# A change to a kernel

A Trainium2 kernel in raw Bass. Each change is traced through the code before it is run; then its result is given, and at the end why.

## The kernel

This version passes the check below. Parts that the changes do not touch are left out, as marked.

~~~python
from contextlib import ExitStack
import numpy as np
import concourse.bass as bass
from concourse import mybir
F32 = mybir.dt.float32
F32R = mybir.dt.float32r
I32 = mybir.dt.int32
ALU = mybir.AluOpType
# ... lines 9 to 14 stand in the diff
        self.n, self.k, self.r, self.least = n, k, r, least
    def past(self, depth):
        if isinstance(self.n, int):
            return self.n >= depth
        assert self.least >= depth
        return True
def pipeline(eng, total, lag, ring, step, between=None, loop=True, peeled=1):
    def at(s, r, k, least):
        def turn(d):
            if isinstance(s, int):
                n = s - d
                return Turn(n, n % ring, n // ring, n) if 0 <= n < total else None
            return Turn(s - d, (k - d) % ring, r + (k - d) // ring, least - d)
        return turn
    for s in range(peeled * ring if loop else total):
        step(at(s, 0, s % ring, s))
        if between and s == 0:
            between()
    if loop:
        with eng.Fori(peeled, total // ring) as r:
            for k in range(ring):
                step(at(r * ring + k, r, k, peeled * ring + k))
# ... lines 37 to 48 stand in the diff
    NT = B * S // P
    G = 4
    NG = NT // G
    GT = G * P
    BG = GT // S
    TB = S // P
    HEADS = 16
    HD = D // HEADS
    E, _, F = gate_w.shape
    FC = [P, P, F - 2 * P]
# ... lines 59 to 64 stand in the diff
    EPS = 1e-5
    assert D == P and len(FC) == 3 and 0 < FC[2] <= P and TILES % 8 == 0
    with ExitStack() as ctx:
        def sb(name, shape, dt=F32):
            return ctx.enter_context(nc.sbuf_tensor(name, shape, dt))
        def sem(name):
            return ctx.enter_context(nc.semaphore(name))
        acc = sb("acc", [P, NT, D])
        rec = sb("rec", [P, NT, REC])
        xT = sb("xT", [P, NT * P])
        W = sb("W", [P, E + 1, WCOLS], F32R)
        stage = sb("stage", [P, 2, GU + NC * P])
        split = sb("split", [P, 8192], F32R)
        work = sb("work", [P, 8392])
        ident = sb("ident", [P, P])
        head_rows = sb("head_rows", [P, HEADS])
        head_block = sb("head_block", [P, HEADS, HD])
        before = sb("before", [P, P])
# ... lines 83 to 86 left out
        router_sb = sb("router_sb", [P, E])
        rbias = sb("rbias", [P, E])
        bpb = sb("bpb", [P, D])
        cw = sb("cw", [P, 3])
        cb = sb("cb", [P, 1])
        pad = sb("pad", [P, REC])
# ... lines 93 to 98 stand in the diff
        tile_no = sb("tile_no", [P, TILES])
        mv = sb("mv", [P, NT, 2])
        small = sb("small", [P, 14, NT])
        cols = sb("cols", [P, 6, E])
# ... lines 103 to 109 stand in the diff
                n = int(np.prod(shape))
                v = base[:, at[0]:at[0] + n]
                at[0] += n
# ... lines 113 to 118 left out
        qT = take(2, GT)
# ... lines 120 to 129 left out
        L = take(NT, E)
        ex = take(NT, E)
        first = take(NT, E)
        second = take(NT, E)
        chosen = take(NT, E)
        L2 = take(NT, E)
        tmp = take(NT, E)
        upto = take(E, NT)
# ... lines 138 to 144 stand in the diff
        y_s = take(G, D)
        take = area(work)
        FP = NC * P
# ... lines 148 to 150 left out
        y_buf = take(4, D)
        xs = stage[:, :, :].rearrange("p a b -> p (a b)")[:, 0:8 * REC].rearrange("p (t w) -> p t w", w=REC)
        take = area(split)
        xh_s = take(2, GT)
        xl_s = take(2, GT)
# ... lines 156 to 158 left out
        xh_e = take(2, D)
# ... lines 160 to 165 left out
        def w_down(e):
            return W[:, e, 2 * GU:WCOLS].rearrange("p (c w) -> p c w", c=NC)
        PS = ctx.enter_context(nc.psum_tensor("PS", [P, 8, 512], F32))
        kv_psum = PS[:, 1:3, :].rearrange("p b (t w) -> p (b t) w", w=2 * D)
        consts_in = sem("consts_in")
        x_in = [sem(f"x_in{j}") for j in range(NG)]
        pool_const = sem("pool_const")
        masks_ready = sem("masks_ready")
        pad_ready = sem("pad_ready")
        slots_cleared = sem("slots_cleared")
# ... lines 176 to 181 stand in the diff
        xn_ready = sem("xn_ready")
# ... lines 183 to 192 stand in the diff
        counts_mm = sem("counts_mm")
        routed = sem("routed")
        tiles_ready = sem("tiles_ready")
        spread = sem("spread")
# ... lines 197 to 217 left out
        sh_xh = sem("sh_xh")
        sh_xl = sem("sh_xl")
        sh_gu_mm = sem("sh_gu_mm")
# ... lines 221 to 224 left out
        sh_y_mm = sem("sh_y_mm")
        sh_y_act = sem("sh_y_act")
        sh_step = sem("sh_step")
        sh_added = sem("sh_added")
        h_clear = sem("h_clear")
        xs_in = [sem(f"xs_in{j}") for j in range(2)]
        ex_xT_mm = sem("ex_xT_mm")
        ex_xh = sem("ex_xh")
        ex_xl = sem("ex_xl")
        ex_gu_mm = sem("ex_gu_mm")
# ... lines 235 to 241 left out
        meta_step = sem("meta_step")
        meta_ready = sem("meta_ready")
        ex_y = sem("ex_y")
        sends = sem("sends")
        sp_loads = sem("sp_loads")
        act_holds = sem("act_holds")
        y_sent = [sem(f"y_sent{j}") for j in range(4)]
        pair_in = [sem(f"pair_in{j}") for j in range(4)]
        fin_step = sem("fin_step")
        fin_ready = sem("fin_ready")
# ... lines 252 to 256 left out
        N_CONST = 8
        @block.sync
        def _(sp):
            for g in range(NG):
                sp.dma_start(acc[:, G * g:G * g + G, :], x_rows[:, G * g:G * g + G, :]).then_inc(x_in[g], 16)
            def load_weights(gate, up, down, k):
                sp.dma_start(stage[:, k, 0:F], gate).then_inc(stage_in[k], 16)
                sp.dma_start(stage[:, k, F:GU], up).then_inc(stage_in[k], 16)
                d = stage[:, k, GU:].rearrange("p (c w) -> p c w", c=NC)
                sp.dma_start(d[:, 0:2, :], down[0:2 * P, :].rearrange("(c p) w -> p c w", p=P)).then_inc(stage_in[k], 16)
                sp.dma_start(d[0:FC[2], 2, :], down[2 * P:F, :]).then_inc(stage_in[k], 16)
            sp.wait_ge(stage_clear, 1)
            load_weights(sh_gate_w, sh_up_w, sh_down_w, 0)
            load_weights(gate_w[0], up_w[0], down_w[0], 1)
            sp.wait_ge(pad_ready, 1)
            sp.dma_start(slot_rows, pad[:, :].unsqueeze(1).to_broadcast([P, TILES, REC])).then_inc(slots_cleared, 16)
            for e in range(1, E):
                sp.wait_ge(w_split, e)
                load_weights(gate_w[e], up_w[e], down_w[e], (e + 1) % 2)
            sp.wait_ge(w_split, E + 1)
            sp.wait_ge(spread, 16 * 2 * NT)
            def xs_load(turn):
                t = turn(0)
                if t.past(2):
                    sp.wait_ge(ex_xT_mm, 4 * t.n - 4)
                    sp.sem_inc(sp_loads, 1)
                    sp.wait_ge(meta_ready, t.n - 1)
                    sp.sem_inc(sp_loads, 1)
                sp.dma_start(xs[:, 4 * t.k:4 * t.k + 4, :],
                             slot_rows[:, bass.ds(t.n * 4, 4), :]).then_inc(xs_in[t.k], 16)
            pipeline(sp, TILES // 4, 0, 2, xs_load)
            for j in range(4):
                sp.wait_ge(y_sent[j], 16 * TILES // 4)
            pair = pair_out.rearrange("(t p) d -> p t d", p=P)
            Q = NT // 4
# ... lines 292 to 298 stand in the diff
                sp.dma_start(out_rows[:, j * Q:(j + 1) * Q, :], acc[:, j * Q:(j + 1) * Q, :]).then_inc(stored, 16)
            sp.wait_ge(stored, 64)
        @block.gpsimd
        def _(pool):
            c = Chain(pool, pool_const)
            pool.memset(stage[:, :, GU + 2 * P:], 0.0).then_inc(stage_clear, 1)
# ... lines 305 to 314 stand in the diff
                                      base=0, pattern=[[-HD, HEADS]], channel_multiplier=1))
            c.link(pool.affine_select(out=head_rows[:, :], in_=head_rows[:, :], compare_op=ALU.is_ge, fill=0.0,
                                      base=HD - 1, pattern=[[HD, HEADS]], channel_multiplier=-1))
            pool.tensor_copy(head_block[:, :, :], head_rows[:, :].unsqueeze(2).to_broadcast([P, HEADS, HD]))
            c.link(pool.memset(before[:, :], 1.0))
            c.link(pool.affine_select(out=before[:, :], in_=before[:, :], compare_op=ALU.is_gt, fill=0.0,
                                      base=0, pattern=[[1, P]], channel_multiplier=-1))
            c.link(pool.memset(same_expert[:, :, :], 1.0))
# ... lines 323 to 359 stand in the diff
            pe.wait_ge(consts_in, 16 * N_CONST)
            def norm_step(turn):
                if t := turn(0):
                    pe.wait_ge(xn_ready, t.n + 1)
# ... lines 364 to 384 stand in the diff
                nc.tensor.matmul(PS[:, 6, 0:NT * E], before[:, :], m, start=True, stop=True)
                nc.tensor.matmul(PS[:, 6, NT * E:2 * NT * E], ones[:, :], m, start=True, stop=True).then_inc(counts_mm, 1)
            def attention_step(turn):
# ... lines 388 to 426 left out
                if t := turn(2):
                    pe.wait_ge(at_ready, t.n + 1)
                    if t.past(1):
                        pe.wait_ge(proj_added, t.n)
                    for j in range(G):
                        m = nc.tensor.matmul(PS[:, 7, j * D:(j + 1) * D], atT[:, t.k, j * P:(j + 1) * P], wp_sb[:, :],
# ... lines 433 to 439 stand in the diff
                nc.tensor.matmul(out_ap, lh, rl, start=False, stop=False)
                return nc.tensor.matmul(out_ap, ll, rh, start=False, stop=True)
            def shared_step(turn):
                gu, y = turn(1), turn(2)
                for c in range(NC):
                    if gu:
                        par = (gu.k + c) % 2
                        if c == 0:
                            pe.wait_ge(sh_xl, gu.n + 1)
                        if gu.past(1) or c >= 2:
                            pe.wait_ge(sh_h, gu.n * NC + c - 1)
                        for which in range(2):
                            a = which * F + c * P
                            m = products(PS[0:FC[c], 2 * which + par, :],
# ... lines 454 to 463 stand in the diff
                        m.then_inc(sh_y_mm, 1)
            def down(out_ap, wd, hidden):
                for c in range(NC):
                    nc.tensor.matmul(out_ap, hidden(c, 0), wd[0:FC[c], c, :], start=(c == 0), stop=False)
                    m = nc.tensor.matmul(out_ap[:, 0:D], hidden(c, 1), wd[0:FC[c], c, 0:P],
                                         start=False, stop=(c == NC - 1))
# ... lines 470 to 475 stand in the diff
                    tile_expert[0:1, bass.ds(first, 4)], engines=(mybir.EngineType.PE,), min_val=0, max_val=E - 1,
                    skip_runtime_bounds_check_because="a count of seven comparisons")[1])
            known = {}
            def expert_step(turn):
                if t := turn(1):
                    if t.k == 7:
# ... lines 482 to 487 stand in the diff
                        pe.wait_ge(ex_h, t.n - 1)
                    p = t.k % 2
                    g, u = PS[:, p, 0:F], PS[:, 2 + p, 0:F]
                    nc.tensor.matmul(g, xh_e[:, p, :], w[:, 0:F], start=True, stop=False)
                    nc.tensor.matmul(g, xh_e[:, p, :], w[:, GU:GU + F], start=False, stop=False)
                    nc.tensor.matmul(u, xh_e[:, p, :], w[:, F:GU], start=True, stop=False)
# ... lines 494 to 505 stand in the diff
                        pe.wait_ge(ex_hl, t.n - 1)
                    p = t.k % 2
                    for c in range(NC):
                        m = nc.tensor.transpose(PS[:, 4 + p, c * P:(c + 1) * P], h_e[:, p, c * P:(c + 1) * P], ident[:, :])
                    m.then_inc(ex_hT_mm, 1)
                if t := turn(3):
                    wd = W[:, bass.ds(known[t.k], 1), 2 * GU:WCOLS].rearrange("p e (c w) -> p (e c) w", c=NC)
                    pe.wait_ge(ex_hl, t.n + 1)
                    if t.past(1):
                        pe.wait_ge(ex_y, t.n)
# ... lines 516 to 520 left out
        def _(act):
            for dst, src in ((wq_sb, wqT), (wkv_sb, wkvT), (wp_sb, wpT), (cw, conv_w), (router_sb, router_w)):
                act.dma_start(dst[:, :], src).then_inc(consts_in, 16)
# ... lines 524 to 543 stand in the diff
                    if t.past(2):
                        act.wait_ge(num_mm, t.n - 1)
                    nc.scalar.activation(qT[:, t.k, :], PS[:, 0, :], ACT.Relu, scale=-1.0).then_inc(act_step, 1)
                    act.wait_ge(act_step, 2 * t.n + 1)
                    nc.scalar.activation(qT[:, t.k, :], qT[:, t.k, :], ACT.Exp, scale=-1.0).then_inc(q_act, 1)
# ... lines 549 to 553 left out
                    nc.scalar.copy(vb[:, t.k * G:(t.k + 1) * G, 0:D], kv_psum[:, :, D:2 * D]).then_inc(v_act, 1)
                    act.wait_ge(act_step, 2 * t.n + 2)
                    nc.scalar.activation(kk, kk, ACT.Exp, scale=-1.0).then_inc(k_act, 1)
                if t := turn(0):
                    act.dma_start(xr[:, t.k, :], xT[:, bass.ds(t.n * GT, GT)]).then_inc(xr_in[t.k], 16)
                if t := turn(1):
                    if t.past(2):
                        act.wait_ge(at_ready, t.n - 1)
                        act.sem_inc(act_holds, 1)
                    nc.scalar.activation(loc[:, t.k, :], xT[:, bass.ds(t.n * GT, GT)], ACT.Identity,
                                         bias=cb[:, 0:1], scale=cw[:, 1:2]).then_inc(loc_act, 1)
# ... lines 565 to 578 stand in the diff
                        act.wait_ge(sh_gu_mm, m + 1)
# ... lines 580 to 612 stand in the diff
                    if t.past(2):
                        act.wait_ge(ex_y_mm, t.n - 1)
                    nc.scalar.copy(hh_e[:, p, :], PS[:, 4 + p, 0:FP]).then_inc(ex_hh, 1)
                if t := turn(3):
                    p = t.k % 2
                    act.wait_ge(ex_y_mm, t.n + 1)
                    act.wait_ge(meta_ready, 2 * t.r + t.k // 4 + 1)
                    if t.past(2):
                        act.wait_ge(ex_y, t.n - 1)
                    nc.scalar.activation(y_half[:, p, :], PS[:, 7, P:2 * P], ACT.Copy,
                                         scale=wslot[:, t.k:t.k + 1]).then_inc(ex_y_act, 1)
            pipeline(act, TILES, 3, 8, expert_step)
        @block.vector
        def _(dve):
# ... lines 627 to 636 left out
            veps, std, r, t1, t2, rstd = (small[:, i, :] for i in range(6))
            c.link(V.tensor_scalar(veps, mv[:, :, 1], EPS, None, ALU.add))
            assert c.n == NORM_VAR
            dve.wait_ge(std_ready, 1)
            c.link(V.reciprocal(r, std))
            c.link(V.tensor_tensor(t1, r, r, ALU.mult))
# ... lines 643 to 660 stand in the diff
            c.link(V.tensor_tensor(L, PS[:, 4, 0:NT * E].rearrange("p (t e) -> p t e", e=E), by_expert(rbias[:, :]), ALU.add))
            c.link(V.tensor_reduce(m1, L, AX.X, ALU.max))
# ... lines 663 to 684 stand in the diff
            c.link(V.tensor_tensor(w2, p2, t2, ALU.mult))
            c.link(V.tensor_tensor(t1, i1, i2, ALU.is_lt))
# ... lines 687 to 696 stand in the diff
            c.link(V.tensor_tensor_scan(upto.rearrange(flat), same_expert[:, :, :].rearrange(flat),
                                        totals.rearrange(flat), 0.0, ALU.mult, ALU.add))
            n_tiles, ends, base = cols[:, 0, :], cols[:, 1, :], cols[:, 2, :]
# ... lines 700 to 708 left out
            c.link(V.tensor_tensor(pos, PS[:, 6, 0:NT * E].rearrange("p (t e) -> p t e", e=E),
                                   upto.rearrange("p e t -> p t e"), ALU.add))
            c.link(V.tensor_tensor(pos, pos, chosen, ALU.mult))
# ... lines 712 to 727 stand in the diff
            def attention_step(turn):
                if t := turn(1):
# ... lines 730 to 732 left out
                    V.scalar_tensor_tensor(l3[:, :, 1:S], x3[:, :, 0:S - 1], cw[:, 0:1], l3[:, :, 1:S],
                                           ALU.mult, ALU.add).then_inc(conv_step, 1)
                    dve.wait_ge(conv_step, t.n + 1)
                    V.scalar_tensor_tensor(l3[:, :, 0:S - 1], x3[:, :, 1:S], cw[:, 2:3], l3[:, :, 0:S - 1],
                                           ALU.mult, ALU.add).then_inc(loc_ready, 1)
                if t := turn(0):
                    dve.wait_ge(q_act, t.n + 1)
                    V.scalar_tensor_tensor(qT[:, t.k, :], PS[:, 0, :], 0.0, qT[:, t.k, :],
                                           ALU.max, ALU.add).then_inc(q_ready, 1)
                if t := turn(1):
# ... lines 743 to 749 left out
                    V.tensor_tensor(km[:, :, D:D + HEADS], st[:, :, D:D + 1].to_broadcast([P, BG, HEADS]),
                                    head_rows[:, :].unsqueeze(1).to_broadcast([P, BG, HEADS]), ALU.mult).then_inc(kvm_ready, 1)
                if t := turn(2):
# ... lines 753 to 756 left out
                    V.tensor_tensor(atT[:, t.k, :], PS[:, 6, :], loc[:, t.k, :], ALU.add).then_inc(at_ready, 1)
                if t := turn(0):
                    dve.wait_ge(k_act, t.n + 1)
                    kk = kb[:, t.k * G:(t.k + 1) * G, :]
                    V.scalar_tensor_tensor(kk, kv_psum[:, :, 0:D], 0.0, kk, ALU.max, ALU.add).then_inc(k_ready, 1)
                if t := turn(1):
# ... lines 763 to 767 left out
                    V.reciprocal(rden, den).then_inc(num_step, 1)
# ... lines 769 to 777 left out
                if t := turn(2):
                    dve.wait_ge(proj_mm, t.n + 1)
# ... lines 780 to 791 stand in the diff
                        dve.wait_ge(sh_silu, m + 1)
# ... lines 793 to 832 stand in the diff
                    p = t.k % 2
                    V.tensor_tensor(xl_e[:, p, :], PS[:, 6, 0:P], xh_e[:, p, :].bitcast(F32),
                                    ALU.subtract).then_inc(ex_xl, 1)
                if t := turn(1):
# ... lines 837 to 840 left out
                    V.tensor_tensor(h_e[:, p, 0:F], PS[:, 2 + p, 0:F], silu_e[:, p, :], ALU.mult).then_inc(ex_h, 1)
                if t := turn(2):
                    p = t.k % 2
                    dve.wait_ge(ex_hh, t.n + 1)
                    V.tensor_tensor(hl_e[:, p, :], PS[:, 4 + p, 0:FP], hh_e[:, p, :].bitcast(F32),
# ... lines 846 to 853 stand in the diff
                    V.scalar_tensor_tensor(y_buf[:, t.k % 4, :], PS[:, 7, 0:P],
                                           wslot[:, t.k:t.k + 1], y_half[:, p, :], ALU.mult, ALU.add).then_inc(ex_y, 1)
            pipeline(dve, TILES, 3, 8, expert_step)
            Q = NT // 4
            for j in range(4):
                dve.wait_ge(pair_in[j], 32)
                a = acc[:, j * Q:(j + 1) * Q, :]
# ... lines 861 to 867 stand in the diff
def kernel(**inputs):
    import concourse.bacc as bacc
# ... lines 870 to 872 left out
    def dram(name, a):
        a = np.ascontiguousarray(a)
        arrays[name] = a
        return nc.dram_tensor(name, a.shape, mybir.dt.from_np(a.dtype), kind="ExternalInput").ap()
# ... lines 877 to 884 left out
    slots = nc.dram_tensor("slots", (n_slots, d + 4), F32, kind="Internal").ap()
    pair_out = nc.dram_tensor("pair_out", (2 * tokens + n_slots, d), F32, kind="Internal").ap()
# ... lines 887 to 889 left out
~~~

## The check

Each version is built for the chip and then run in the instruction-level simulator with its race detector on. The run must end, and the outputs must be finite and agree with the reference within bounds. A version can fail by a data race, a semaphore race, a deadlock, NaN or inf, wrong values, a read of memory that it has not written, or a refusal by the build. The simulator fills memory that was never written with NaN and refuses most reads of bytes that still belong to an earlier tile.

## Change 1, to the kernel above

~~~diff
--- before.py
+++ after.py
@@ -9,6 +9,7 @@
 ACT = mybir.ActivationFunctionType
 AX = mybir.AxisListType
 P = 128
+BY_ACT = [0, 1, 4, 5]
 NORM_VAR = 3
 class Turn:
     def __init__(self, n, k, r, least):
@@ -37,12 +38,14 @@
     for s in range(total, total + lag):
         step(at(s, 0, s % ring, s))
 class Chain:
-    def __init__(self, eng, sem, start=0):
-        self.eng, self.sem, self.n = eng, sem, start
+    def __init__(self, eng, sem, start=0, hold=None):
+        self.eng, self.sem, self.n, self.hold = eng, sem, start, hold
     def link(self, ins):
         self.n = self.n + 1
         ins.then_inc(self.sem, 1)
         self.eng.wait_ge(self.sem, self.n)
+        if self.hold is not None:
+            self.eng.sem_inc(self.hold, 1)
 def build(nc, x, wqT, wkvT, wpT, bp, conv_w, conv_b, router_w, router_b,
           gate_w, up_w, down_w, sh_gate_w, sh_up_w, sh_down_w, out, slots, pair_out):
     B, S, D = x.shape
@@ -59,6 +62,7 @@
     NC = len(FC)
     TILES = NT * 2 + E
     REC = D + 4
+    LOW, ROW, HIGH = slice(0, 2 + D), slice(2, 2 + D), slice(2, REC)
     GU = 2 * F
     WCOLS = 2 * GU + NC * 2 * P
     TOK = NT * P
@@ -93,6 +97,8 @@
         slot_id = sb("slot_id", [P, TILES])
         same_expert = sb("same_expert", [P, E, NT])
         expert_id = sb("expert_id", [P, E])
+        expert_id_up = sb("expert_id_up", [P, E])
+        tile_ends = sb("tile_ends", [P, 2, TILES])
         tile_expert = sb("tile_expert", [P, TILES], I32)
         slot_lo = sb("slot_lo", [P, NT], I32)
         slot_hi = sb("slot_hi", [P, NT], I32)
@@ -103,7 +109,7 @@
         counts_i = sb("counts_i", [P, 2, E], I32)
         dest = sb("dest", [P, 8], I32)
         wslot = sb("wslot", [P, 8])
-        meta = sb("meta", [P, 6, 4])
+        meta = sb("meta", [P, 4, 4])
         def area(base):
             at = [0]
             def take(*shape):
@@ -138,7 +144,6 @@
         pos = first
         totals = second.rearrange("p t e -> p (t e)").rearrange("p (e t) -> p e t", e=E)
         stats = work[:, routing_at:routing_at + NT * 6].rearrange("p (t s) -> p t s", s=6)
-        lgT = qT[0:E, :, :]
         take = area(work)
         silu_s = take(2, GT)
         h_s = take(2, GT)
@@ -176,6 +181,7 @@
         stage_in = [sem(f"stage_in{j}") for j in range(2)]
         stage_clear = sem("stage_clear")
         w_high = sem("w_high")
+        w_high_act = sem("w_high_act")
         w_split = sem("w_split")
         ln_step = sem("ln_step")
         std_ready = sem("std_ready")
@@ -183,10 +189,9 @@
         bias_added = sem("bias_added")
         xT_mm = sem("xT_mm")
         xT_out = sem("xT_out")
-        lg_mm = sem("lg_mm")
-        lg_out = sem("lg_out")
         logits_mm = sem("logits_mm")
         rt_step = sem("rt_step")
+        tile_step = sem("tile_step")
         shifted = sem("shifted")
         exp_ready = sem("exp_ready")
         chosen_ready = sem("chosen_ready")
@@ -292,7 +297,7 @@
             for j in range(4):
                 sp.dma_start(xT[:, j * Q * P:(j + 1) * Q * P].rearrange("p (t d) -> p t d", d=D),
                              pair[:, j * Q:(j + 1) * Q, :]).then_inc(pair_in[j], 16)
-                sp.dma_start(rec[:, j * Q:(j + 1) * Q, 0:D],
+                sp.dma_start(rec[:, j * Q:(j + 1) * Q, ROW],
                              pair[:, NT + j * Q:NT + (j + 1) * Q, :]).then_inc(pair_in[j], 16)
             for j in range(4):
                 sp.wait_ge(fin_ready, j + 1)
@@ -305,10 +310,11 @@
             c.link(pool.memset(ident[:, :], 0.0))
             c.link(pool.affine_select(out=ident[:, :], in_=ident[:, :], compare_op=ALU.not_equal, fill=1.0,
                                       base=0, pattern=[[-1, P]], channel_multiplier=1))
-            c.link(pool.memset(pad[:, 0:D], 0.0))
-            c.link(pool.memset(pad[:, D:D + 1], float(2 * TOK)))
-            c.link(pool.memset(pad[:, D + 1:D + 2], -1.0))
-            pool.memset(pad[:, D + 2:REC], 0.0).then_inc(pad_ready, 1)
+            c.link(pool.memset(pad[:, ROW], 0.0))
+            for i in (0, REC - 2):
+                c.link(pool.memset(pad[:, i:i + 1], float(TOK)))
+                c.link(pool.memset(pad[:, i + 1:i + 2], 0.0))
+            pool.sem_inc(pad_ready, 1)
             pool.memset(ones[:, :], 1.0)
             c.link(pool.memset(head_rows[:, :], 1.0))
             c.link(pool.affine_select(out=head_rows[:, :], in_=head_rows[:, :], compare_op=ALU.is_ge, fill=0.0,
@@ -323,37 +329,69 @@
             pool.memset(same_expert[:, :, 0:1], 0.0)
             exact = {"allow_small_or_imprecise_dtypes": True}
             pool.iota(expert_id[:, :], [[1, E]], base=0, channel_multiplier=0, **exact)
+            pool.iota(expert_id_up[:, :], [[1, E]], base=E, channel_multiplier=0, **exact)
             pool.iota(tile_no[:, :], [[1, TILES]], base=0, channel_multiplier=0, **exact)
             pool.iota(slot_id[:, :], [[P, TILES]], base=0, channel_multiplier=1, **exact)
             pool.memset(vb[:, :, D:D + 1], 1.0)
-            pool.iota(rec[:, :, D], [[P, NT]], base=0, channel_multiplier=1, **exact).then_inc(masks_ready, 1)
+            pool.iota(rec[:, :, 0], [[P, NT]], base=-TOK, channel_multiplier=1, **exact)
+            pool.iota(rec[:, :, REC - 2], [[P, NT]], base=0, channel_multiplier=1, **exact).then_inc(masks_ready, 1)
+            by_pool = 0
             for n in range(E + 1):
+                if n == 4:
+                    pool.wait_ge(consts_in, 16 * N_CONST)
+                    pool.wait_ge(xn_ready, NG)
+                    pool.tensor_tensor(acc[:, :, :], acc[:, :, :], bpb[:, :].unsqueeze(1).to_broadcast([P, NT, D]),
+                                       ALU.add).then_inc(bias_added, 1)
                 k, e = n % 2, (n - 1) % (E + 1)
                 pool.wait_ge(stage_in[k], 64 * (n // 2 + 1))
                 d, d_in = w_down(e), stage[:, k, GU:].rearrange("p (c w) -> p c w", c=NC)
-                pool.tensor_copy(W[:, e, 0:GU], stage[:, k, 0:GU])
-                pool.tensor_copy(d[:, :, 0:P], d_in).then_inc(w_high, 1)
-                pool.wait_ge(w_high, n + 1)
+                if n in BY_ACT:
+                    pool.wait_ge(w_high_act, BY_ACT.index(n) + 1)
+                else:
+                    pool.tensor_copy(W[:, e, 0:GU], stage[:, k, 0:GU])
+                    pool.tensor_copy(d[:, :, 0:P], d_in).then_inc(w_high, 1)
+                    by_pool += 1
+                    pool.wait_ge(w_high, by_pool)
                 pool.tensor_tensor(W[:, e, GU:2 * GU], stage[:, k, 0:GU], W[:, e, 0:GU].bitcast(F32), ALU.subtract)
                 pool.tensor_tensor(d[:, :, P:2 * P], d_in, d[:, :, 0:P].bitcast(F32), ALU.subtract).then_inc(w_split, 1)
-            pool.wait_ge(consts_in, 16 * N_CONST)
-            pool.wait_ge(xn_ready, NG)
-            pool.tensor_tensor(acc[:, :, :], acc[:, :, :], bpb[:, :].unsqueeze(1).to_broadcast([P, NT, D]),
-                               ALU.add).then_inc(bias_added, 1)
             pool.wait_ge(routed, 1)
             pool.wait_ge(slots_cleared, 16)
             for t in range(NT):
-                for at in (slot_lo, slot_hi):
-                    pool.indirect_dma_start(out=slots, out_offset=bass.IndirectOffsetOnAxis(ap=at[:, t:t + 1], axis=0),
-                                            in_=rec[:, t, :], in_offset=None).then_inc(spread, 16)
-            def send(turn):
-                t = turn(0)
-                pool.wait_ge(ex_y, t.n + 1)
-                pool.sem_inc(sends, 1)
-                pool.indirect_dma_start(out=pair_out,
-                                        out_offset=bass.IndirectOffsetOnAxis(ap=dest[:, t.k:t.k + 1], axis=0),
-                                        in_=y_buf[:, t.k % 4, :], in_offset=None).then_inc(y_sent[t.k % 4], 16)
-            pipeline(pool, TILES, 0, 8, send)
+                for at, part in ((slot_lo, LOW), (slot_hi, HIGH)):
+                    pool.indirect_dma_start(out=slots.rearrange("n (a b) -> (n a) b", b=2), out_offset=bass.IndirectOffsetOnAxis(ap=at[:, t:t + 1], axis=0),
+                                            in_=rec[:, t, part], in_offset=None).then_inc(spread, 16)
+            def slot_data(t):
+                pool.wait_ge(xs_in[t.k], 16 * (t.r + 1))
+                if t.past(2):
+                    for j in range(4):
+                        pool.wait_ge(y_sent[j], 16 * (t.n - 1))
+                        pool.sem_inc(sends, 1)
+                c = Chain(pool, meta_step, t.n * 4, hold=sends)
+                four = slice(4 * t.k, 4 * t.k + 4)
+                m4 = xs[:, four, :]
+                place, none = meta[:, 2 * t.k, :], meta[:, 2 * t.k + 1, :]
+                pool.tensor_tensor(wslot[:, four], m4[:, :, 1], m4[:, :, REC - 1], ALU.add)
+                c.link(pool.tensor_tensor(place, m4[:, :, 0], m4[:, :, REC - 2], ALU.add))
+                c.link(pool.tensor_single_scalar(none, place, float(2 * TOK), ALU.is_ge))
+                c.link(pool.tensor_tensor(none, none, slot_id[:, bass.ds(t.n * 4, 4)], ALU.mult))
+                c.link(pool.tensor_tensor(place, place, none, ALU.add))
+                pool.tensor_copy(dest[:, four], place).then_inc(meta_ready, 1)
+            def send_step(turn):
+                ahead, t = turn(0), turn(1)
+                if t:
+                    pool.wait_ge(meta_ready, t.n + 1)
+                    pool.sem_inc(sends, 1)
+                for j in range(4):
+                    if ahead and j == 2:
+                        slot_data(ahead)
+                    if t:
+                        pool.wait_ge(ex_y, 4 * t.n + j + 1)
+                        pool.sem_inc(sends, 1)
+                        k = 4 * t.k + j
+                        pool.indirect_dma_start(out=pair_out,
+                                                out_offset=bass.IndirectOffsetOnAxis(ap=dest[:, k:k + 1], axis=0),
+                                                in_=y_buf[:, j, :], in_offset=None).then_inc(y_sent[j], 16)
+            pipeline(pool, TILES // 4, 1, 2, send_step)
         @block.tensor
         def _(pe):
             pe.wait_ge(masks_ready, 1)
@@ -364,21 +402,15 @@
                     if t.past(2):
                         pe.wait_ge(xT_out, t.n - 1)
                     for j in range(G):
-                        m = nc.tensor.transpose(PS[:, t.k, j * P:(j + 1) * P], rec[:, t.n * G + j, 0:D], ident[:, :])
+                        m = nc.tensor.transpose(PS[:, t.k, j * P:(j + 1) * P], rec[:, t.n * G + j, ROW], ident[:, :])
                     m.then_inc(xT_mm, 1)
                 if t := turn(1):
                     pe.wait_ge(xT_out, t.n + 1)
-                    if t.past(2):
-                        pe.wait_ge(lg_out, t.n - 1)
-                    nc.tensor.matmul(PS[0:E, 2 + t.k, :], router_sb[:, :], xT[:, bass.ds(t.n * GT, GT)],
-                                     start=True, stop=True).then_inc(lg_mm, 1)
-                if t := turn(2):
-                    pe.wait_ge(lg_out, t.n + 1)
-                    for j in range(G):
-                        m = nc.tensor.matmul(PS[:, 4, bass.ds((t.n * G + j) * E, E)], lgT[:, t.k, j * P:(j + 1) * P],
-                                             ident[0:E, 0:E], start=True, stop=True)
+                    for j in range(t.n * G, t.n * G + G):
+                        m = nc.tensor.matmul(PS[:, 4, j * E:(j + 1) * E], xT[:, j * P:(j + 1) * P], router_sb[:, :],
+                                             start=True, stop=True)
                     m.then_inc(logits_mm, 1)
-            pipeline(pe, NG, 2, 2, norm_step, loop=False)
+            pipeline(pe, NG, 1, 2, norm_step, loop=False)
             def count_tokens():
                 pe.wait_ge(chosen_ready, 1)
                 m = chosen.rearrange("p t e -> p (t e)")
@@ -433,7 +465,7 @@
                                              start=True, stop=True)
                     m.then_inc(proj_mm, 1)
             pipeline(pe, NG, 2, 2, attention_step, between=count_tokens, peeled=2)
-            pe.wait_ge(w_split, E + 1)
+            pe.wait_ge(w_split, 1)
             def products(out_ap, left, right):
                 (lh, ll), (rh, rl) = left, right
                 nc.tensor.matmul(out_ap, lh, rh, start=True, stop=False)
@@ -454,10 +486,10 @@
                                          (W[:, E, a:a + FC[c]], W[:, E, GU + a:GU + a + FC[c]]),
                                          (xh_s[:, gu.k, :], xl_s[:, gu.k, :]))
                         m.then_inc(sh_gu_mm, 1)
-                    if c == 1 and y:
+                    if c == NC - 1 and y:
                         pe.wait_ge(sh_hl, y.n * NC + NC)
-                        if y.past(1):
-                            pe.wait_ge(sh_added, y.n)
+                        if y.past(2):
+                            pe.wait_ge(sh_added, y.n - 1)
                         for j in range(G):
                             m = down(PS[:, 4 + 2 * y.k + j // 2, (j % 2) * 2 * P:(j % 2 + 1) * 2 * P], w_down(E),
                                      lambda c, h, j=j: (hh_s, hl_s)[h][0:FC[c], y.k * NC + c, j * P:(j + 1) * P])
@@ -470,6 +502,7 @@
                 return m
             pipeline(pe, NG, 2, 2, shared_step, peeled=2)
             pe.wait_ge(tiles_ready, 1)
+            pe.wait_ge(w_split, E + 1)
             pe.wait_ge(h_clear, 1)
             def experts_of(first):
                 return list(nc.values_load_multi_w_load_instructions(
@@ -482,6 +515,13 @@
                         known.update(enumerate(experts_of(t.n - 3), 4))
                     if t.k % 4 == 0:
                         known.update(enumerate(experts_of(t.n), t.k))
+                if t := turn(0):
+                    pe.wait_ge(xs_in[t.k // 4], 16 * (t.r + 1))
+                    if t.past(1):
+                        pe.wait_ge(ex_xl, t.n)
+                    nc.tensor.transpose(PS[:, 6, 0:P], xs[:, t.k, ROW],
+                                        ident[:, :]).then_inc(ex_xT_mm, 1)
+                if t := turn(1):
                     w = W[:, bass.ds(known[t.k], 1), 0:2 * GU].rearrange("p e w -> p (e w)")
                     pe.wait_ge(ex_xl, t.n + 1)
                     if t.past(2):
@@ -494,12 +534,6 @@
                     nc.tensor.matmul(u, xh_e[:, p, :], w[:, GU + F:2 * GU], start=False, stop=False)
                     nc.tensor.matmul(g, xl_e[:, p, :], w[:, 0:F], start=False, stop=True)
                     nc.tensor.matmul(u, xl_e[:, p, :], w[:, F:GU], start=False, stop=True).then_inc(ex_gu_mm, 1)
-                if t := turn(0):
-                    pe.wait_ge(xs_in[t.k // 4], 16 * (t.r + 1))
-                    if t.past(1):
-                        pe.wait_ge(ex_xl, t.n)
-                    nc.tensor.transpose(PS[:, 6, 0:P], xs[:, t.k, 0:D],
-                                        ident[:, :]).then_inc(ex_xT_mm, 1)
                 if t := turn(2):
                     pe.wait_ge(ex_h, t.n + 1)
                     if t.past(2):
@@ -524,20 +558,26 @@
             act.dma_start(cb[:, :], conv_b.unsqueeze(1)).then_inc(consts_in, 16)
             act.dma_start(rbias[:, :], router_b.partition_broadcast(P)).then_inc(consts_in, 16)
             act.dma_start(bpb[:, :], bp.partition_broadcast(P)).then_inc(consts_in, 16)
+            def high_parts(turns):
+                for n in turns:
+                    act.wait_ge(stage_in[n % 2], 64 * (n // 2 + 1))
+                    e = (n - 1) % (E + 1)
+                    nc.scalar.copy(W[:, e, 0:GU], stage[:, n % 2, 0:GU])
+                    nc.scalar.copy(w_down(e)[:, :, 0:P],
+                                   stage[:, n % 2, GU:].rearrange("p (c w) -> p c w", c=NC)).then_inc(w_high_act, 1)
+            high_parts(BY_ACT[:2])
             act.wait_ge(ln_step, NORM_VAR)
             nc.scalar.activation(small[:, 1, :], small[:, 0, :], ACT.Sqrt).then_inc(std_ready, 1)
             def norm_step(turn):
                 if t := turn(0):
                     act.wait_ge(xT_mm, t.n + 1)
                     nc.scalar.copy(xT[:, bass.ds(t.n * GT, GT)], PS[:, t.k, :]).then_inc(xT_out, 1)
-                if t := turn(1):
-                    act.wait_ge(lg_mm, t.n + 1)
-                    if t.past(2):
-                        act.wait_ge(logits_mm, t.n - 1)
-                    nc.scalar.copy(lgT[:, t.k, :], PS[0:E, 2 + t.k, :]).then_inc(lg_out, 1)
-            pipeline(act, NG, 1, 2, norm_step, peeled=2)
+            pipeline(act, NG, 0, 2, norm_step)
+            high_parts(BY_ACT[2:])
             act.wait_ge(shifted, 1)
             nc.scalar.activation(ex, ex, ACT.Exp).then_inc(exp_ready, 1)
+            act.wait_ge(shifted, 2)
+            nc.scalar.activation(small[:, 5, :], small[:, 5, :], ACT.Exp).then_inc(exp_ready, 1)
             def attention_step(turn):
                 if t := turn(1):
                     act.wait_ge(q_mm, t.n + 1)
@@ -565,14 +605,14 @@
             act.wait_ge(xT_out, NG)
             pipeline(act, NG, 1, 2, attention_step, peeled=2)
             act.wait_ge(proj_mm, NG)
-            act.wait_ge(w_split, E + 1)
             y_psum = [PS[:, 4 + 2 * k:6 + 2 * k, :].rearrange("p b (t w) -> p (b t) w", w=2 * P) for k in range(2)]
             def shared_step(turn):
-                if t := turn(0):
-                    if t.past(2):
-                        act.wait_ge(sh_gu_mm, NC * (t.n - 1))
-                    nc.scalar.copy(xh_s[:, t.k, :], xT[:, bass.ds(t.n * GT, GT)]).then_inc(sh_xh, 1)
-                gu, y = turn(1), turn(2)
+                if t := turn(3):
+                    act.wait_ge(sh_y_mm, t.n + 1)
+                    if t.past(1):
+                        act.wait_ge(sh_added, t.n)
+                    nc.scalar.copy(y_s, y_psum[t.k][:, :, P:2 * P]).then_inc(sh_y_act, 1)
+                gu, before_gu = turn(1), turn(2)
                 for c in range(NC):
                     if gu:
                         par, m = (gu.k + c) % 2, gu.n * NC + c
@@ -580,33 +620,31 @@
                         if gu.past(1) or c >= 2:
                             act.wait_ge(sh_h, m - 1)
                         nc.scalar.activation(silu_s[0:FC[c], par, :], PS[0:FC[c], par, :], ACT.Silu).then_inc(sh_silu, 1)
-                    high = (gu, c - 1) if c else (y, NC - 1)
-                    if high[0]:
-                        t, c1 = high
+                    t, c1 = (gu, c - 1) if c else (before_gu, NC - 1)
+                    if t:
                         act.wait_ge(sh_h, t.n * NC + c1 + 1)
                         if t.past(2):
                             act.wait_ge(sh_y_mm, t.n - 1)
                         nc.scalar.copy(hh_s[0:FC[c1], t.k * NC + c1, :], h_s[0:FC[c1], (t.k + c1) % 2, :]).then_inc(sh_hh, 1)
-                    if c == 1 and y:
-                        act.wait_ge(sh_y_mm, y.n + 1)
-                        if y.past(1):
-                            act.wait_ge(sh_added, y.n)
-                        nc.scalar.copy(y_s, y_psum[y.k][:, :, P:2 * P]).then_inc(sh_y_act, 1)
-            pipeline(act, NG, 2, 2, shared_step, peeled=3)
+                    if c == 0 and (t := turn(0)):
+                        if t.past(2):
+                            act.wait_ge(sh_gu_mm, NC * (t.n - 1))
+                        nc.scalar.copy(xh_s[:, t.k, :], xT[:, bass.ds(t.n * GT, GT)]).then_inc(sh_xh, 1)
+            pipeline(act, NG, 3, 2, shared_step, peeled=2)
             act.wait_ge(sh_added, NG)
             def expert_step(turn):
+                if t := turn(0):
+                    act.wait_ge(ex_xT_mm, t.n + 1)
+                    if t.past(2):
+                        act.wait_ge(ex_gu_mm, t.n - 1)
+                    p = t.k % 2
+                    nc.scalar.copy(xh_e[:, p, :], PS[:, 6, 0:P]).then_inc(ex_xh, 1)
                 if t := turn(1):
                     p = t.k % 2
                     act.wait_ge(ex_gu_mm, t.n + 1)
                     if t.past(2):
                         act.wait_ge(ex_h, t.n - 1)
                     nc.scalar.activation(silu_e[:, p, :], PS[:, p, 0:F], ACT.Silu).then_inc(ex_silu, 1)
-                if t := turn(0):
-                    act.wait_ge(ex_xT_mm, t.n + 1)
-                    if t.past(2):
-                        act.wait_ge(ex_gu_mm, t.n - 1)
-                    p = t.k % 2
-                    nc.scalar.copy(xh_e[:, p, :], PS[:, 6, 0:P]).then_inc(ex_xh, 1)
                 if t := turn(2):
                     p = t.k % 2
                     act.wait_ge(ex_hT_mm, t.n + 1)
@@ -643,18 +681,17 @@
             c.link(V.tensor_tensor(t2, t1, veps, ALU.mult))
             c.link(V.tensor_scalar(t1, t2, -0.5, 1.5, ALU.mult, ALU.add))
             c.link(V.tensor_tensor(rstd, r, t1, ALU.mult))
-            with dve.Fori(0, NG) as g:
-                for j in range(G):
-                    t = g * G + j
-                    m = V.tensor_scalar(rec[:, bass.ds(t, 1), 0:D], acc[:, bass.ds(t, 1), :],
-                                        mv[:, bass.ds(t, 1), 0], rstd[:, bass.ds(t, 1)], ALU.subtract, ALU.mult)
-                m.then_inc(xn_ready, 1)
+            for t in range(NT):
+                m = V.tensor_scalar(rec[:, t, ROW], acc[:, t, :], mv[:, t, 0:1], rstd[:, t:t + 1],
+                                    ALU.subtract, ALU.mult)
+                if t % G == G - 1:
+                    m.then_inc(xn_ready, 1)
             c = Chain(dve, rt_step)
             def by_token(v):
                 return v.unsqueeze(2).to_broadcast([P, NT, E])
             def by_expert(v):
                 return v.unsqueeze(1).to_broadcast([P, NT, E])
-            (m1, i1, m2, i2, ssum, rsum, p1, p2, t1, t2, w1, w2, hi, lo) = (small[:, i, :] for i in range(14))
+            (m1, i1, m2, i2, ssum, e2, p1, p2, t1, t2, w1, w2, hi, lo) = (small[:, i, :] for i in range(14))
             dve.wait_ge(masks_ready, 1)
             dve.wait_ge(consts_in, 16 * N_CONST)
             dve.wait_ge(logits_mm, NG)
@@ -663,22 +700,19 @@
             V.tensor_tensor(ex, L, by_token(m1), ALU.subtract).then_inc(shifted, 1)
             def largest(values, m, i, mask):
                 c.link(V.tensor_tensor(tmp, values, by_token(m), ALU.is_equal))
-                c.link(V.tensor_scalar(tmp, tmp, -float(E), float(E), ALU.mult, ALU.add))
-                c.link(V.tensor_tensor(tmp, tmp, by_expert(expert_id[:, :]), ALU.add))
+                c.link(V.scalar_tensor_tensor(tmp, tmp, -float(E), by_expert(expert_id_up[:, :]), ALU.mult, ALU.add))
                 c.link(V.tensor_reduce(i, tmp, AX.X, ALU.min))
                 c.link(V.tensor_tensor(mask, by_expert(expert_id[:, :]), by_token(i), ALU.is_equal))
             largest(L, m1, i1, first)
             c.link(V.scalar_tensor_tensor(L2, first, -3.0e38, L, ALU.mult, ALU.add))
             c.link(V.tensor_reduce(m2, L2, AX.X, ALU.max))
+            V.tensor_tensor(e2, m2, m1, ALU.subtract).then_inc(shifted, 1)
             largest(L2, m2, i2, second)
             V.tensor_tensor(chosen, first, second, ALU.add).then_inc(chosen_ready, 1)
-            dve.wait_ge(exp_ready, 1)
+            dve.wait_ge(exp_ready, 2)
             c.link(V.tensor_reduce(ssum, ex, AX.X, ALU.add))
-            c.link(V.reciprocal(rsum, ssum))
-            c.link(V.tensor_tensor(ex, ex, by_token(rsum), ALU.mult))
-            for mask, p in ((first, p1), (second, p2)):
-                c.link(V.tensor_tensor(tmp, ex, mask, ALU.mult))
-                c.link(V.tensor_reduce(p, tmp, AX.X, ALU.add))
+            c.link(V.reciprocal(p1, ssum))
+            c.link(V.tensor_tensor(p2, e2, p1, ALU.mult))
             c.link(V.scalar_tensor_tensor(t1, p1, 1e-20, p2, ALU.add, ALU.add))
             c.link(V.reciprocal(t2, t1))
             c.link(V.tensor_tensor(w1, p1, t2, ALU.mult))
@@ -687,10 +721,10 @@
             c.link(V.tensor_tensor(t2, i1, i2, ALU.is_gt))
             c.link(V.tensor_tensor(p1, w1, t1, ALU.mult))
             c.link(V.tensor_tensor(p2, w2, t2, ALU.mult))
-            c.link(V.tensor_tensor(rec[:, :, D + 2], p1, p2, ALU.add))
+            c.link(V.tensor_tensor(rec[:, :, 1], p1, p2, ALU.add))
             c.link(V.tensor_tensor(p1, w1, t2, ALU.mult))
             c.link(V.tensor_tensor(p2, w2, t1, ALU.mult))
-            c.link(V.tensor_tensor(rec[:, :, D + 3], p1, p2, ALU.add))
+            c.link(V.tensor_tensor(rec[:, :, REC - 1], p1, p2, ALU.add))
             dve.wait_ge(counts_mm, 1)
             c.link(V.tensor_copy(totals, PS[:, 6, NT * E:2 * NT * E].rearrange("p (t e) -> p e t", e=E)))
             flat = "p e t -> p (e t)"
@@ -712,16 +746,9 @@
             c.link(V.tensor_reduce(hi, pos, AX.X, ALU.max))
             c.link(V.tensor_reduce(lo, pos, AX.X, ALU.add))
             c.link(V.tensor_tensor(lo, lo, hi, ALU.subtract))
-            V.tensor_copy(rec[:, :, D + 1], hi)
-            V.tensor_copy(slot_hi[:, :], hi)
-            V.tensor_copy(slot_lo[:, :], lo).then_inc(routed, 1)
-            at, nxt = L2.rearrange("p t e -> p (t e)")[:, 0:TILES], L.rearrange("p t e -> p (t e)")[:, 0:TILES]
-            c.link(V.tensor_scalar(at, tile_no[:, :], ends[:, 0:1], None, ALU.is_ge))
-            for e in range(1, E - 1):
-                c.link(V.scalar_tensor_tensor(nxt, tile_no[:, :], ends[:, e:e + 1], at, ALU.is_ge, ALU.add))
-                at, nxt = nxt, at
-            V.tensor_copy(tile_expert[:, :], at).then_inc(tiles_ready, 1)
-            dve.wait_ge(tiles_ready, 1)
+            V.tensor_scalar(slot_hi[:, :], hi, float(REC // 2), 1.0, ALU.mult, ALU.add)
+            V.tensor_scalar(slot_lo[:, :], lo, float(REC // 2), None, ALU.mult).then_inc(routed, 1)
+            dve.wait_ge(routed, 1)
             dve.wait_ge(bias_added, 1)
             num_psum = [PS[:, 4 + b, 0:2 * (D + HEADS)].rearrange("p (t w) -> p t w", t=2) for b in range(2)]
             seq = "p (b s) -> p b s"
@@ -780,12 +807,22 @@
                     a = acc[:, bass.ds(t.n * G, G), :].rearrange("p t d -> p (t d)")
                     V.tensor_tensor(a, PS[:, 7, :], a, ALU.add).then_inc(proj_added, 1)
             pipeline(dve, NG, 2, 2, attention_step, peeled=2)
+            c = Chain(dve, tile_step)
+            at, nxt = tile_ends[:, 0, :], tile_ends[:, 1, :]
+            c.link(V.tensor_scalar(at, tile_no[:, :], ends[:, 0:1], None, ALU.is_ge))
+            for e in range(1, E - 1):
+                c.link(V.scalar_tensor_tensor(nxt, tile_no[:, :], ends[:, e:e + 1], at, ALU.is_ge, ALU.add))
+                at, nxt = nxt, at
+            V.tensor_copy(tile_expert[:, :], at).then_inc(tiles_ready, 1)
             def shared_step(turn):
-                gu, y = turn(1), turn(2)
-                if t := turn(0):
-                    dve.wait_ge(sh_xh, t.n + 1)
-                    V.tensor_tensor(xl_s[:, t.k, :], xT[:, bass.ds(t.n * GT, GT)], xh_s[:, t.k, :].bitcast(F32),
-                                    ALU.subtract).then_inc(sh_xl, 1)
+                if t := turn(3):
+                    dve.wait_ge(sh_y_act, t.n + 1)
+                    a = acc[:, bass.ds(t.n * G, G), :]
+                    V.tensor_tensor(a, PS[:, 4 + 2 * t.k:6 + 2 * t.k, :].rearrange("p b (t w) -> p (b t) w", w=2 * P)[:, :, 0:P],
+                                    a, ALU.add).then_inc(sh_step, 1)
+                    dve.wait_ge(sh_step, t.n + 1)
+                    V.tensor_tensor(a, a, y_s, ALU.add).then_inc(sh_added, 1)
+                gu, before_gu = turn(1), turn(2)
                 for c in range(NC):
                     if gu:
                         par, m, f = (gu.k + c) % 2, gu.n * NC + c, FC[c]
@@ -793,40 +830,18 @@
                         if gu.past(1) or c >= 2:
                             dve.wait_ge(sh_hl, m - 1)
                         V.tensor_tensor(h_s[0:f, par, :], PS[0:f, 2 + par, :], silu_s[0:f, par, :], ALU.mult).then_inc(sh_h, 1)
-                    low = (gu, c - 1) if c else (y, NC - 1)
-                    if low[0]:
-                        t, c1 = low
+                    t, c1 = (gu, c - 1) if c else (before_gu, NC - 1)
+                    if t:
                         dve.wait_ge(sh_hh, t.n * NC + c1 + 1)
                         V.tensor_tensor(hl_s[0:FC[c1], t.k * NC + c1, :], h_s[0:FC[c1], (t.k + c1) % 2, :],
                                         hh_s[0:FC[c1], t.k * NC + c1, :].bitcast(F32), ALU.subtract).then_inc(sh_hl, 1)
-                    if c == 1 and y:
-                        dve.wait_ge(sh_y_act, y.n + 1)
-                        a = acc[:, bass.ds(y.n * G, G), :]
-                        V.tensor_tensor(a, PS[:, 4 + 2 * y.k:6 + 2 * y.k, :].rearrange("p b (t w) -> p (b t) w", w=2 * P)[:, :, 0:P],
-                                        a, ALU.add).then_inc(sh_step, 1)
-                        dve.wait_ge(sh_step, y.n + 1)
-                        V.tensor_tensor(a, a, y_s, ALU.add).then_inc(sh_added, 1)
-            pipeline(dve, NG, 2, 2, shared_step, peeled=2)
+                    if c == 0 and (t := turn(0)):
+                        dve.wait_ge(sh_xh, t.n + 1)
+                        V.tensor_tensor(xl_s[:, t.k, :], xT[:, bass.ds(t.n * GT, GT)], xh_s[:, t.k, :].bitcast(F32),
+                                        ALU.subtract).then_inc(sh_xl, 1)
+            pipeline(dve, NG, 3, 2, shared_step, peeled=2)
             dve.wait_ge(sh_added, NG)
             V.memset(h_e[:, :, F:FP], 0.0).then_inc(h_clear, 1)
-            LINKS = 8
-            def slot_data(t):
-                dve.wait_ge(xs_in[t.k // 4], 16 * (t.r + 1))
-                n0 = (2 * t.r + t.k // 4) * LINKS
-                c = Chain(dve, meta_step, n0)
-                is_hi, not_hi, a, b, is_pad, d = (meta[:, i, :] for i in range(6))
-                m4 = xs[:, t.k:t.k + 4, :]
-                token, high, wl, wh = (m4[:, :, D + i] for i in range(4))
-                ids = slot_id[:, bass.ds(t.n, 4)]
-                c.link(V.tensor_tensor(is_hi, high, ids, ALU.is_equal))
-                c.link(V.tensor_tensor(not_hi, high, ids, ALU.not_equal))
-                c.link(V.tensor_tensor(a, is_hi, wh, ALU.mult))
-                c.link(V.tensor_tensor(b, not_hi, wl, ALU.mult))
-                c.link(V.tensor_tensor(wslot[:, t.k:t.k + 4], a, b, ALU.add))
-                c.link(V.scalar_tensor_tensor(d, is_hi, float(TOK), token, ALU.mult, ALU.add))
-                c.link(V.tensor_scalar(is_pad, high, 0.0, None, ALU.is_lt))
-                c.link(V.tensor_tensor(is_pad, is_pad, ids, ALU.mult))
-                V.tensor_tensor(dest[:, t.k:t.k + 4], d, is_pad, ALU.add).then_inc(meta_ready, 1)
             def expert_step(turn):
                 if t := turn(0):
                     dve.wait_ge(ex_xh, t.n + 1)
@@ -846,8 +861,6 @@
                                     ALU.subtract).then_inc(ex_hl, 1)
                 if t := turn(3):
                     p = t.k % 2
-                    if t.k % 4 == 0:
-                        slot_data(t)
                     dve.wait_ge(ex_y_act, t.n + 1)
                     if t.past(4):
                         dve.wait_ge(y_sent[t.k % 4], 16 * (2 * t.r + t.k // 4))
@@ -861,7 +874,7 @@
                 V.tensor_tensor(a, a, xT[:, j * Q * P:(j + 1) * Q * P].rearrange("p (t d) -> p t d", d=D),
                                 ALU.add).then_inc(fin_step, 1)
                 dve.wait_ge(fin_step, j + 1)
-                V.tensor_tensor(a, a, rec[:, j * Q:(j + 1) * Q, 0:D], ALU.add).then_inc(fin_ready, 1)
+                V.tensor_tensor(a, a, rec[:, j * Q:(j + 1) * Q, ROW], ALU.add).then_inc(fin_ready, 1)
 _SHAPES = [("L0_attn_bp", None), ("L0_attn_conv_w", None), ("L0_attn_conv_b", None), ("L0_ffn_router_w", None),
            ("L0_ffn_router_b", None), ("L0_ffn_gate_w", None), ("L0_ffn_up_w", None), ("L0_ffn_down_w", None),
            ("L0_ffn_sh_gate_w", None), ("L0_ffn_sh_up_w", None), ("L0_ffn_sh_down_w", None)]
~~~

### Trace

1. Hunks in order.
 - `BY_ACT`, and `Chain(hold=)` using `sends`. `LOW/ROW/HIGH` shift the record: element 0 holds token−TOK, 1 the low weight, 2..D+1 the row, D+2 the token, D+3 the high weight.
 - New `expert_id_up` and `tile_ends`; `meta` shrinks; `lgT` goes. Semaphores `w_high_act` and `tile_step` replace `lg_mm` and `lg_out`.
 - SP loads into `rec[..ROW]`.
 - Pool: pad values, iotas, bias add moved to n==4, high parts shared with ACT, two-part scatter, `slot_data` moved here.
 - PE: direct logits in bank 4, earlier shared start, later y, transpose before gate/up.
 - ACT: high parts, second Exp, shared lag 3.
 - DVE: unrolled norm, shorter routing, `tile_ends` after attention, shared lag 3, no `slot_data`.

2. Weights. For n=0,1 ACT waits `stage_in[n % 2]` ≥ 64, copies, and raises `w_high_act` to 1, 2. Pool waits for those, subtracts, and raises `w_split`. For n=2,3 Pool copies itself, with `by_pool` = 1, 2. For n=4 ACT waits `stage_in[0]` ≥ 192, which is SP's e=3 load after `w_split` ≥ 3 (Pool n=2). For n=5 it needs e=4 after `w_split` ≥ 4 (Pool n=3). No wait leads back to a later ACT instruction. A stage reload follows `w_split`, which follows ACT's increment, so ACT's reads are over. The zeroed tail reaches ACT through `stage_clear`, SP and `stage_in`.

3. Can the bias add block at n==4? `xn_ready` ≥ NG needs DVE's norm, which needs `std_ready` from ACT after n=0,1 only. The static loop increments at t%4==3, so NG times. DVE's reads of `acc` finish before NG is reached. No cycle.

4. Logits. `matmul(PS[:, 4, j*E..], xT[:, j*P..], router_sb)` gives [tokens, E] directly. PE is built with `loop=False`, so `range(t.n * G, ...)` has integers. Each column group is a single start/stop matmul; per the Trainium skill's PSUM page, the bits cleared by a later start leave data intact. The last turn(1) waits `xT_out` ≥ NG before banks 0 and 1 are reused. ACT's loop has no `past`, so no assert.

5. Routing. `tmp*(-E) + (id+E)` gives id on a match and id+E otherwise; the minimum is the same index as before. Is `e2` (small row 5) still `rstd`? DVE passed `logits_mm` ≥ NG, which follows every norm, so it is dead. ACT exponentiates it after `shifted` ≥ 2, and DVE waits `exp_ready` ≥ 2. p1 = 1/ssum and p2 = exp(m2−m1)/ssum match the old masked sums.

6. Records. D+4 = 132 elements, so 66 pairs per slot. Low: `lo*66` pairs, 130 elements covering 0..129. High: `hi*66+1` starts at element 2 and covers 2..131. What is left comes from the pad, TOK and 0 at the other end. Low place = token−TOK+TOK; high place = TOK+token; an untouched slot gives 2·TOK and adds its slot id. Weights add with 0. `rec[:, :, 1]` is w1·t1+w2·t2 (the lower expert) and the last element is the crossed sum: consistent. `slots_cleared` precedes the scatter.

7. Is a 130-element source legal against an indirect target viewed in rows of 2? The index step is 2 elements and each partition's run is contiguous in DRAM, within the slot. The printed code shows no builder rule on this; the Trainium skill does not say. It stays a risk, not a finding.

8. Pad. The pad `memset`s for the row and both end pairs are all linked, so each is waited for before `pool.sem_inc(pad_ready, 1)`. All 132 elements are written. That closes it.

9. `slot_data`, quad n, at j==2 of quad n−1's sends. For n=0 and 1 no reuse wait. For n=2, `y_sent[j]` ≥ 16 means quad 0's sends are done with `dest`, and its `ex_y` done, so ACT and DVE have finished with `wslot`. Can quad n−1's send on `y_sent[0]` fill that count? DVE waits `y_sent[0]` ≥ 16(n−1) before the `ex_y` that permits that send, so the count was complete. For j=2,3 the quad n−1 sends are not issued yet. Four links against `t.n * 4` agree. In the loop `least` is 2+k, so `past(2)` holds.

10. Consumers. `wslot` is written before the linked operations and `meta_ready`; ACT waits `meta_ready` ≥ quad+1 and DVE follows through `ex_y_act`. Pool partitions stay within each core, so the GPSIMD cross-core warning does not bite. SP reloads `xs` after `meta_ready` ≥ n−1 and `ex_xT_mm` ≥ 4n−4: both readers of quad n−2 are done. That load needs quad n−2's metadata, hence `ex_y` ≥ 4(n−3)+2, eight PE steps back. The last quad is sent by the lag of 1. No cycle.

11. Shared pipeline at step s. PE c=0 needs xl(s−1), from DVE step s−1. c=2 needs h(s−1,0) from DVE step s, which first adds y(s−3), whose `sh_y_mm` PE raised at the end of step s−1. That y needed hl(s−3,2), made at DVE step s−1 c=0. Closed. y(s−2) reuses banks of y(s−4): `sh_added` ≥ y.n−1 is that tile. `least` is 4, so turn(3) gives 1 for `past(1)` and turn(2) gives 2 for `past(2)`; the asserts hold. The tail with lag 3 adds y(NG−1) at s=NG+2.

12. Does PE reading W at `w_split` ≥ 1 suffice? n=0 gives e=E, the shared expert; the full wait precedes experts. ACT's dropped `w_split` wait guarded neither `split` nor `work`: Pool writes neither of them there, and `proj_mm` ≥ NG remains.

13. Expert reorder. transpose(s) waits `ex_xl` ≥ s, the same value gate/up(s−1) needs, so bank 6 is free. ACT's xh(s) needs gate/up(s−2), PE step s−1. No cycle.

14. `tile_ends`: seven comparisons in a private buffer, chained on `tile_step`; `ends` lies in `cols`. Before attention DVE now waits `routed`, after chained reads of `work`.

15. Space: growth is 32+576−32 = 576 bytes. The extents B, S and F are not printed, so no total can be formed.

16. No ordering, value or count fault was found. The riskiest new accesses are the indirect scatter in rows of 2, which nothing printed refuses, and `dest`/`wslot` reuse, closed by `pool.wait_ge(y_sent[j], 16 * (t.n - 1))`. The forecast is a pass.

Verdict before the run: it passes the check (chance of passing: 80 in 100).

### Result

The version passed the check.

## Why change 1 passed

A near version failed with a data race:

~~~text
RaceCondition: Single-core race (core 0)
WRITE(meta) without proper synchronization with prior op READ(meta) which is Pool instruction #128, but this WRITE is only synchronized with Pool instructions through #127.
Prior Instruction I-465 :  PL TensorCopy wait:S[meta_step]>=4 out=[dt.int32@dest_set:[[8, 128], [1, 4]]] in=[dt.float32@meta_set:[[8, 128], [1, 4]]]  update:S[meta_ready]++1
Current Instruction I-468 :  PL TensorTensor out=[dt.float32@meta_set:[[8, 128], [1, 4]]] in=[dt.float32@stage_set+528:[[2144, 128], [132, 4]], dt.float32@stage_set+658:[[2144, 128], [132, 4]]] op=AluOpType.add  update:S[meta_step]++1
~~~

From that version to this one (the hunks that bear on the fault; 2 others are left out):

~~~diff
--- before.py
+++ after.py
@@ -108,5 +110,5 @@
         dest = sb("dest", [P, 8], I32)
         wslot = sb("wslot", [P, 8])
-        meta = sb("meta", [P, 2, 4])
+        meta = sb("meta", [P, 4, 4])
         def area(base):
             at = [0]
@@ -359,19 +361,29 @@
                     pool.indirect_dma_start(out=slots.rearrange("n (a b) -> (n a) b", b=2), out_offset=bass.IndirectOffsetOnAxis(ap=at[:, t:t + 1], axis=0),
                                             in_=rec[:, t, part], in_offset=None).then_inc(spread, 16)
-            def send(turn):
-                if t := turn(0):
-                    pool.wait_ge(xs_in[t.k], 16 * (t.r + 1))
-                    c = Chain(pool, meta_step, t.n * 4)
-                    four = slice(4 * t.k, 4 * t.k + 4)
-                    m4 = xs[:, four, :]
-                    pool.tensor_tensor(wslot[:, four], m4[:, :, 1], m4[:, :, REC - 1], ALU.add)
-                    c.link(pool.tensor_tensor(place, m4[:, :, 0], m4[:, :, REC - 2], ALU.add))
-                    c.link(pool.tensor_single_scalar(none, place, float(2 * TOK), ALU.is_ge))
-                    c.link(pool.tensor_tensor(none, none, slot_id[:, bass.ds(t.n * 4, 4)], ALU.mult))
-                    c.link(pool.tensor_tensor(place, place, none, ALU.add))
-                    pool.tensor_copy(dest[:, four], place).then_inc(meta_ready, 1)
-                if t := turn(1):
+            def slot_data(t):
+                pool.wait_ge(xs_in[t.k], 16 * (t.r + 1))
+                if t.past(2):
+                    for j in range(4):
+                        pool.wait_ge(y_sent[j], 16 * (t.n - 1))
+                        pool.sem_inc(sends, 1)
+                c = Chain(pool, meta_step, t.n * 4, hold=sends)
+                four = slice(4 * t.k, 4 * t.k + 4)
+                m4 = xs[:, four, :]
+                place, none = meta[:, 2 * t.k, :], meta[:, 2 * t.k + 1, :]
+                pool.tensor_tensor(wslot[:, four], m4[:, :, 1], m4[:, :, REC - 1], ALU.add)
+                c.link(pool.tensor_tensor(place, m4[:, :, 0], m4[:, :, REC - 2], ALU.add))
+                c.link(pool.tensor_single_scalar(none, place, float(2 * TOK), ALU.is_ge))
+                c.link(pool.tensor_tensor(none, none, slot_id[:, bass.ds(t.n * 4, 4)], ALU.mult))
+                c.link(pool.tensor_tensor(place, place, none, ALU.add))
+                pool.tensor_copy(dest[:, four], place).then_inc(meta_ready, 1)
+            def send_step(turn):
+                ahead, t = turn(0), turn(1)
+                if t:
                     pool.wait_ge(meta_ready, t.n + 1)
-                    for j in range(4):
+                    pool.sem_inc(sends, 1)
+                for j in range(4):
+                    if ahead and j == 2:
+                        slot_data(ahead)
+                    if t:
                         pool.wait_ge(ex_y, 4 * t.n + j + 1)
                         pool.sem_inc(sends, 1)
@@ -380,6 +392,5 @@
                                                 out_offset=bass.IndirectOffsetOnAxis(ap=dest[:, k:k + 1], axis=0),
                                                 in_=y_buf[:, j, :], in_offset=None).then_inc(y_sent[j], 16)
-            place, none = meta[:, 0, :], meta[:, 1, :]
-            pipeline(pool, TILES // 4, 1, 2, send)
+            pipeline(pool, TILES // 4, 1, 2, send_step)
         @block.tensor
         def _(pe):
~~~

The easiest place to break is Pool's reuse of `meta` between two calls of `slot_data`. The last instruction of one call, `pool.tensor_copy(dest[:, four], place).then_inc(meta_ready, 1)`, reads `place`. It is not linked, so nothing in that call waits for it.

In the near version `place` and `none` were one pair for all quads, `place, none = meta[:, 0, :], meta[:, 1, :]`. The message names that buffer: I-465, the TensorCopy, reads `place` in `meta_set`; I-468, the next quad's add into `place` (its second add, after the one into `wslot`), writes the same bytes, synchronized only through Pool instruction #127 while the read is #128. There the wait `pool.wait_ge(meta_ready, t.n + 1)` stood in the turn(1) part, after the next quad's metadata had been issued.

Two changes close it now, and by the printed order either would do alone. The wait now comes before `slot_data(ahead)`, so quad 1 is prepared after `meta_ready` >= 1, past quad 0's copy. `meta[:, 2 * t.k, :], meta[:, 2 * t.k + 1, :]` gives neighbouring quads separate rows. The same rows return two quads later; before that, `send_step` has executed `pool.wait_ge(meta_ready, t.n + 1)` for the intervening quad: quad 2 is prepared in the step that opens with `meta_ready` >= 2, past quad 0's copy.

The rule, that Pool's own earlier read must be properly synchronized with before its bytes are rewritten, comes from the message.

The trace in hindsight. The forecast was right, but no step tested the pair that broke nearby. Step 9 decided the Pool part: it closes `dest` and `wslot` reuse and names only those; `meta` reuse is never examined, though step 1 notes "`meta` shrinks" (6 rows to 4). Step 16 repeats the omission by naming "`dest`/`wslot` reuse" as closed by the `y_sent` wait; `meta` is closed by the row index with the `meta_ready` wait. Step 10's counts recompute: quad n−2's data need `ex_y` up to 4(n−3)+2. Steps 7 and 15 left the scatter view and space open; the pass settles both for this check only, on a chip not run.

To carry over. When a scratch buffer's work moves to a software-pipelined Pool loop, trace the unlinked last reader of one turn to the first writer of the same rows in a later turn, and find the wait between them.
